# A change to a kernel

A Trainium2 kernel in Tile for eight cores. Each change is traced through the code before it is run; then its result is given, and at the end why.

## The inputs

From the reference program:

~~~python
kernel_name = 'mk_adaln_d2_jaxref_r8_d7e0b1'
~~~

The reference program's inputs, by name, type and shape, before any split over the cores:

~~~text
L0_attn_x: bfloat16 [1, 2048, 128]
L0_attn_W_q: bfloat16 [128, 128]
L0_attn_W_dkv: bfloat16 [128, 32]
L0_attn_W_uk: bfloat16 [32, 128]
L0_attn_W_uv: bfloat16 [32, 128]
L0_attn_W_o: bfloat16 [128, 128]
L0_attn_ln_gamma: bfloat16 [32]
L0_attn_ln_beta: bfloat16 [32]
L0_ffn_Wr: bfloat16 [8, 128]
L0_ffn_W1: bfloat16 [8, 128, 512]
L0_ffn_W2: bfloat16 [8, 512, 128]
L0_c: bfloat16 [1, 128]
L0_wmod: bfloat16 [128, 768]
L1_attn_Wq: bfloat16 [16, 8, 8]
L1_attn_Wk: bfloat16 [16, 8, 8]
L1_attn_Wv: bfloat16 [16, 8, 8]
L1_attn_Wo: bfloat16 [128, 128]
L1_ffn_gate_w: bfloat16 [8, 128]
L1_ffn_expert_gate: bfloat16 [8, 352, 128]
L1_ffn_expert_up: bfloat16 [8, 352, 128]
L1_ffn_expert_down: bfloat16 [8, 128, 352]
L1_ffn_shared_gate: bfloat16 [352, 128]
L1_ffn_shared_up: bfloat16 [352, 128]
L1_ffn_shared_down: bfloat16 [128, 352]
L1_c: bfloat16 [1, 128]
L1_wmod: bfloat16 [128, 768]
~~~

## The kernel

This version passes the check below. Parts that the changes do not touch are left out, as marked.

~~~python
import math
from contextlib import ExitStack, nullcontext
import numpy as np
import concourse.bass as bass
import concourse.tile as tile
from concourse import mybir
FP32 = mybir.dt.float32
FP16 = mybir.dt.float16
BF16 = mybir.dt.bfloat16
U32 = mybir.dt.uint32
I32 = mybir.dt.int32
AF = mybir.ActivationFunctionType
ALU = mybir.AluOpType
AX = mybir.AxisListType
T, D, H, HD, NC = 2048, 128, 16, 8, 8
Q = T // NC
EPS = 1e-5
GROUPS = [list(range(8))]
BIG = -30000.0
ALL = ("core_a", "core_b", "hbm")
def input_shard_spec():
    return {f"L1_ffn_expert_{n}": (ALL, None, None) for n in ("gate", "up", "down")}
def _tables():
# ... lines 24 to 28 left out
    for c in range(NC):
        pos = (8 * np.arange(Q) + c).astype(np.float32)
        for p in range(128):
            d = p % 16
            if d < 8:
                ang = (pos * inv[d % 4]).astype(np.float32)
                rope[c, p, 0] = np.cos(ang) * s4
                rope[c, p, 1] = np.sin(ang) * s4 * (-1.0 if d < 4 else 1.0)
        for k in range(128):
            r, i = k // 16, k % 16
            seg = i + (1 if r > c else 0)
            for g in range(4):
                amask[c, 32 * g + seg, k] = 1.0
        for p in range(128):
            col[c, p, (p // 16) % 2] = 1.0
            col[c, p, 4] = 1.0 if p % 16 == 8 else 0.0
        for c2 in range(NC):
            col[c, :, 8 + c2] = 1.0 if c2 < c else 0.0
            col[c, :, 16 + c2] = 0.0
    bmask = np.zeros((128, 2, 32), np.float16)
    for g in range(4):
        for r in range(17):
            for j in range(16):
                bmask[32 * g + r, 0, j] = BIG if r > j else 0.0
                bmask[32 * g + r, 1, j] = BIG
                bmask[32 * g + r, 1, 16 + j] = BIG if r > j else 0.0
    bd = np.zeros((128, 16), np.float32)
    for p in range(128):
        bd[p, p // 8] = 1.0
    thr = np.tile(512.0 * np.arange(9, dtype=np.float32)[None], (128, 1))
    iota8 = np.tile(np.arange(8, dtype=np.float32)[None], (128, 1))
    tri = (np.arange(128)[:, None] < np.arange(128)[None, :]).astype(np.float32)
    misc = np.concatenate([bd, thr, iota8, tri, np.eye(128, dtype=np.float32)], axis=1)
    return rope, amask, col, bmask.reshape(128, 64), misc
def kernel(tc, ins, outs):
    nc = tc.nc
# ... lines 65 to 71 left out
    V, S, G, PE = nc.vector, nc.scalar, nc.gpsimd, nc.tensor
    pid = nc.sync.partition_id()
    with ExitStack() as st:
        wp = st.enter_context(tc.tile_pool(name="w", bufs=1))
        sp = st.enter_context(tc.tile_pool(name="s", bufs=2))
        def wt(shape, dt, name):
            return wp.tile(shape, dt, name=name)
# ... lines 79 to 84 left out
        )
        misc = wt([128, 16 + 9 + 8 + 128 + 128], FP32, "misc")
        nc.scalar.dma_start(out=misc[:], in_=misc_d[:, :])
        bd, thr, iota8 = misc[:, 0:16], misc[:, 16:25], misc[:, 25:33]
        tri, idf = misc[:, 33:161], misc[:, 161:289]
        cvec = wt([128, 2], BF16, "cvec")
        for l in range(2):
            nc.scalar.dma_start(out=cvec[:, l : l + 1], in_=ins[f"L{l}_c"][:, :].rearrange("o d -> d o"))
        wmod = [None, None]
        wmod[0] = wt([128, 768], BF16, "wmod0")
        nc.scalar.dma_start(out=wmod[0][:], in_=ins["L0_wmod"][:, :])
# ... lines 96 to 161 left out
        idb = idb_t[:]
        econst = wt([128, 16], FP32, "econst")
        G.memset(econst[:], math.e)
        okcnt = wt([1, 1], I32, "okcnt")
        junk = wt([128, 2], FP32, "junk")
# ... lines 167 to 181 left out
        def silu_cols(l, pool):
            c32 = sp.tile([128, 4], FP32, name="c32")
            V.tensor_copy(c32[:, 0:1], cvec[:, l : l + 1])
            S.activation(c32[:, 1:2], c32[:, 0:1], AF.Exp, scale=-1.0)
            V.tensor_scalar(c32[:, 2:3], c32[:, 1:2], 1.0, None, ALU.add)
            V.reciprocal(c32[:, 3:4], c32[:, 2:3])
            cs = sp.tile([128, 128], FP16, name="cs")
            V.tensor_scalar(cs[:], c32[:, 0:1].to_broadcast([128, 128]), c32[:, 3:4], None, ALU.mult)
            mc = wt([128, 4], FP32, f"mc{l}")
            gr = wt([128, 2, 128], FP32, f"gr{l}")
            ps = pool.tile([128, 512], FP32, name="ps_m", tag="misc")
            for j, k in enumerate((0, 1, 3, 4)):
                PE.matmul(ps[:, j : j + 1], wmod[l][:, 128 * k : 128 * k + 128], cs[:, 0:1], start=True, stop=True)
            for j, k in enumerate((2, 5)):
                PE.matmul(ps[:, 128 + 128 * j : 256 + 128 * j], cs[:], wmod[l][:, 128 * k : 128 * k + 128], start=True, stop=True)
            V.tensor_copy(mc[:], ps[:, 0:4])
            for j in (1, 3):
                V.tensor_scalar(mc[:, j : j + 1], mc[:, j : j + 1], 1.0, None, ALU.add)
            graw = sp.tile([128, 2, 128], FP32, name="graw")
            V.tensor_copy(graw[:], ps[:, 128:384].rearrange("p (a b) -> p a b", a=2))
            sg = sp.tile([128, 2, 128], FP32, name="sgn")
            V.tensor_scalar(sg[:], graw[:], 0.0, 2.0, ALU.is_ge, ALU.mult)
            ng = sp.tile([128, 2, 128], FP32, name="nabs")
            V.tensor_scalar(ng[:], graw[:], -1.0, None, ALU.mult)
            V.tensor_tensor(ng[:], ng[:], graw[:], ALU.max)
            V.tensor_scalar(ng[:], ng[:], 0.25, None, ALU.max)
            V.scalar_tensor_tensor(gr[:], sg[:], -1.0, ng[:], ALU.add, ALU.mult)
            woa = wt([128, 128], FP16, f"woa{l}")
            V.tensor_tensor(woa[:], wo[l][:], gr[:, 0], ALU.mult)
            return mc, gr, woa
        def norm(src, name):
            n, f = src.shape[1], src.shape[2]
            bs = sp.tile([128, 2, 6], FP32, name="bs")
            mv = sp.tile([128, 2, 2], FP32, name="mv")
            for t in range(n):
                V.bn_stats(bs[:, t], src[:, t])
                V.bn_aggr(mv[:, t], bs[:, t])
            rs = sp.tile([128, 2], FP32, name="rs")
            G.tensor_scalar(rs[:], mv[:, :, 1], EPS, None, ALU.add)
            G.tensor_tensor(rs[:], rs[:], nhalf[:], ALU.pow)
            xn = sp.tile([128, n, f], FP32, name=name)
            for t in range(n):
                V.tensor_scalar(xn[:, t], src[:, t], mv[:, t, 0:1], rs[:, t : t + 1], ALU.subtract, ALU.mult)
            return xn
        def ht(xn, mc, j, pool, want32=False, tag2="misc", hfirst=False, **kw):
            ps = [pool.tile([128, 512], FP32, name="ps_t0", tag="misc"), pool.tile([128, 512], FP32, name="ps_t1", tag=tag2, **kw)]
            h = sp.tile([128, Q], FP16, name="hT")
            h32 = sp.tile([128, Q], FP32, name="hT32") if want32 else None
            half = [slice(128 * t, 128 * t + 128) for t in range(2)]
            for t in range(2):
                PE.transpose(ps[t][:, 0:128], xn[:, t], idf)
            bias, scale = mc[:, j : j + 1], mc[:, j + 1 : j + 2]
            if hfirst:
                for out in (h, h32):
                    S.activation(out[:, half[0]], ps[0][:, 0:128], AF.Identity, bias=bias, scale=scale)
                    V.tensor_scalar(out[:, half[1]], ps[1][:, 0:128], scale, bias, ALU.mult, ALU.add)
            elif want32:
                for t in range(2):
                    S.activation(h[:, half[t]], ps[t][:, 0:128], AF.Identity, bias=bias, scale=scale)
                    V.tensor_scalar(h32[:, half[1 - t]], ps[1 - t][:, 0:128], scale, bias, ALU.mult, ALU.add)
            else:
                S.activation(h[:, half[0]], ps[0][:, 0:128], AF.Identity, bias=bias, scale=scale)
                V.tensor_scalar(h[:, half[1]], ps[1][:, 0:128], scale, bias, ALU.mult, ALU.add)
            return h, h32
        kv = wt([128, 3, 8, Q], FP16, "kv")
        kvf = kv[:].rearrange("p h r f -> p h (r f)")
        def perm(ap):
            return ap.rearrange("p (i b) -> p b i", b=16)
        def unp(ap):
            return ap.rearrange("p (b i) -> p b i", i=16)
        def gather(kmine, vmine):
            with tc.collective(replica_groups=GROUPS, shared_outs=[kv[:]], sems=3) as cc:
                srcs = (kmine[:, 0], vmine[:], kmine[:, 1])
                for sem, slot, src in zip(cc.sems, (0, 2, 1), srcs):
                    cc.remote_dma_broadcast_einops(kv[:, slot], src, remote_sem=sem, repeat="R p f -> S p R f")
                for sem, slot in zip(cc.sems, (0, 2, 1)):
                    cc.wait_inc(sem, 16, acquire=[kv[:, slot]])
        def attention(qm, woa, xres, xname, sub=False, warm=None):
            with tc.tile_pool(name="ps_s", bufs=3, space=bass.MemoryType.PSUM) as pss, tc.tile_pool(
                name="ps_a", bufs=1, space=bass.MemoryType.PSUM
            ) as psa:
                acc = psa.tile([128, 2, 16, 9], FP32, name="acc")
                groups = [(f, i, sd) for f in range(2) for sd in range(2) for i in range(2)]
                qe = {}
                def fill(f, sd, unit, q_ap):
                    ps = pss.tile([128, 2, 512], FP32, name="S")
# ... lines 268 to 272 left out
                    def emit():
                        for k, p in enumerate(unit):
                            for e in range(2):
                                for g in range(2):
                                    rows = slice(64 * sd + 32 * g, 64 * sd + 32 * g + 32)
                                    PE.matmul(
                                        views[k][:, g, e],
                                        kvf[rows, f, bass.ds(2 * p + e, 128, 16)],
                                        q_ap[rows, 32 * p : Q],
                                        start=(k == 0 and e == 0),
                                        stop=False,
                                        skip_group_check=True,
                                    )
                                yield
                        for k, p in enumerate(unit):
                            for g in range(2):
                                rows = slice(64 * sd + 32 * g, 64 * sd + 32 * g + 32)
                                PE.matmul(views[k][:, g, :, 0:32], am[rows, :], bm[rows], start=False, stop=True, skip_group_check=True)
                            yield
                    return views, emit()
                def run(*gens):
                    live = list(gens)
                    while live:
                        live = [x for x in live if next(x, 0) is None]
                mxa = {}
                def mfill(n, unit):
                    f, i, sd = groups[n]
                    return fill(f, sd, unit, qm[:, f, i])
                def efill(n, unit):
                    f, i, sd = groups[n]
                    return fill(f, sd, unit, qe[n])
                def mstep(n, unit, views, via_act):
                    for p, ps in zip(unit, views):
                        if p == 0:
                            mxa[n] = sp.tile([128, 2, 2, Q], FP16, name="mx")
                            S.activation(mxa[n][:], ps, AF.Copy)
                            continue
                        a = mxa[n][:, :, :, 32 * p : Q]
                        if via_act and p < 4:
                            cp = sp.tile([128, 2, 2, Q], FP16, name="mcp")
                            S.activation(cp[:, :, :, 32 * p : Q], ps, AF.Copy)
                            ps = cp[:, :, :, 32 * p : Q]
                        V.tensor_tensor(a, ps, a, ALU.max)
                mfs = {}
                def mf_a(n):
                    mfs[n] = mm = sp.tile([128, 2, Q], FP16, name="mm")
                    V.tensor_tensor(mm[:], mxa[n][:, :, 0], mxa[n][:, :, 1], ALU.max)
                def mf_b(n):
                    f, i, sd = groups[n]
                    mm = mfs[n]
                    tp = psa.tile([128, 2, 2, 128], FP16, name="tp")
                    for g in range(2):
                        for t in range(2):
                            PE.transpose(tp[:, t, g], mm[:, g, 128 * t : 128 * t + 128], id16[:])
                    V.tensor_reduce(
                        m16[2 * sd + i][:].rearrange("p t (g c) -> p t g c", g=4)[:, :, 2 * sd : 2 * sd + 2, 16 * i + 8], tp[:], AX.X, ALU.max, negate=True
                    )
                def mf_d(n):
                    f, i, sd = groups[n]
                    tq = psa.tile([128, 2, 2, 128], FP16, name="tp")
                    for t in range(2):
                        PE.transpose(tq[:, 0, t], m16[2 * sd + i][:, t], id16[:])
                    qe[n] = sp.tile([128, Q], FP16, name="qe", bufs=3)
                    V.tensor_tensor(qe[n][:].rearrange("p (t q) -> p t q", t=2), tq[:, 0], qm[:, f, i].rearrange("p (t q) -> p t q", t=2), ALU.add)
                def estep(n, unit, views):
                    pt = pts[n % 2]
                    for p, ps in zip(unit, views):
                        S.activation(pt[:, 2 * p : 2 * p + 2, :, 32 * p : Q].rearrange("p e g q -> p g e q"), ps, AF.Exp)
                def pvstep(n, p):
                    f, i, sd = groups[n]
                    pt = pts[n % 2]
                    for e in range(2):
                        b = 2 * p + e
                        for g in range(2):
                            h = 8 * f + 4 * sd + 2 * g + i
                            for t in range(2):
                                if t == 0 and b >= 8:
                                    continue
                                PE.matmul(
                                    acc[:, t, h],
                                    pt[:, b, g, 128 * t : 128 * t + 128],
                                    vv[:, b, h],
                                    start=(n == 0 and p == 0 and e == 0 and g == 0 and t == 0),
                                    stop=True,
                                    skip_group_check=True,
                                )
                def load_vv():
                    for bq in range(2):
                        tp = pss.tile([128, 2, 512], FP32, name="S")[:].rearrange("p a b -> p (a b)").bitcast(FP16)
                        for bb in range(8):
                            b = 8 * bq + bb
                            PE.transpose(tp[:, 128 * bb : 128 * bb + 128], kvf[:, 2, bass.ds(b, 128, 16)], id16[:])
                        src = tp[:, 0:1024].rearrange("p (b h d) -> p b h d", b=8, h=16)
                        S.activation(vv[:, 8 * bq : 8 * bq + 8, :, 0:8], src, AF.Copy)
                def vv_piece(j):
                    tp = psa.tile([128, 2, 2, 128], FP16, name="tp")[:].rearrange("p a b c -> p (a b) c")
                    for bb in range(4):
                        PE.transpose(tp[:, bb], kvf[:, 2, bass.ds(4 * j + bb, 128, 16)], id16[:])
                    V.tensor_copy(vv[:, 4 * j : 4 * j + 4, :, 0:8], tp.rearrange("p b (h d) -> p b h d", h=16))
                def mfirst(*ns):
                    f, _, sd = groups[ns[0]]
                    ps = pss.tile([128, 2, 512], FP32, name="S")
                    for k, n in enumerate(ns):
                        for t in range(2):
                            for g in range(2):
                                rows = slice(64 * sd + 32 * g, 64 * sd + 32 * g + 32)
                                PE.matmul(
                                    ps[:, g, 256 * k + 128 * t : 256 * k + 128 * t + 128],
                                    qm[rows, f, groups[n][1], 128 * t : 128 * t + 128],
                                    kvf[rows, f, bass.ds(0, 128, 16)],
                                    start=(k == 0 and t == 0),
                                    stop=(t == 1),
                                    skip_group_check=True,
                                )
                    for k, n in enumerate(ns):
                        for g in range(2):
                            rows = slice(64 * sd + 32 * g, 64 * sd + 32 * g + 32)
                            PE.matmul(ps[:, g, 256 * k : 256 * k + 128], bq[rows, :], am[rows, :], start=False, stop=True, skip_group_check=True)
                    for k, n in enumerate(ns):
                        i = groups[n][1]
                        V.tensor_reduce(
                            m16[2 * sd + i][:].rearrange("p t (g c) -> p g t c", g=4)[:, 2 * sd : 2 * sd + 2, :, 16 * i + 8],
                            ps[:, :, 256 * k : 256 * k + 256].rearrange("p g (t k) -> p g t k", t=2),
                            AX.X,
                            ALU.max,
                            negate=True,
                        )
                with tc.manual_schedule() if sub else nullcontext():
                    units = [(0,), (1, 7), (4,), (2, 6), (3, 5)]
                    nu = len(units)
                    if sub:
# ... lines 404 to 408 left out
                        for at, fn, ns in ((2, vv_piece, (0,)), (3, vv_piece, (1,)), (4, mfirst, (1,)), (4, vv_piece, (2,)), (5, mf_d, (1,)), (5, vv_piece, (3,)), (7, mfirst, (2, 3)), (14, mfirst, (4, 5)), (24, mfirst, (6, 7))):
                            hooks.setdefault(at, []).append((fn, ns))
                            if len(ns) == 2:
                                hooks[at + 2] = [(mf_d, (ns[0],))]
                                hooks[at + 3] = [(mf_d, (ns[1],))]
                    else:
                        lag = 10
                        mseq = [(n, u) for n in range(8) for u in units]
                        hooks = {5 * n + k: [(fn, (n,))] for n in range(8) for k, fn in ((4, mf_a), (5, mf_b), (6, mf_d))}
                    eseq = [(n, u) for n in range(8) for u in units]
                    pvlag, npv, done = 2 if sub else 1, 0, {}
                    def quota(k, es):
                        done[es] = done.get(es, 0) + 1
                        return done[es] <= 2
                    for ms in range(len(eseq) + lag + pvlag):
                        es = ms - lag
# ... lines 425 to 445 left out
                if sub:
                    okv = sp.tile([128, 2, 2, 16], FP32, name="okv")
                    V.tensor_scalar(okv[:, 0], acc[:, :, :, 8], 1e30, None, ALU.is_le)
                    V.tensor_scalar(okv[:, 1], acc[:, :, :, 8], 1e-25, None, ALU.is_ge)
                    okr = sp.tile([128, 1], FP32, name="okr")
                    V.tensor_reduce(okr[:], okv[:].rearrange("p a t h -> p (a t h)"), AX.X, ALU.min)
                    okp = psa.tile([128, 2, 2, 128], FP16, name="tp")[:].rearrange("p a b c -> p (a b c)").bitcast(FP32)
                    PE.matmul(okp[0:1, 0:1], okr[:], ones32[:, 0:1], start=True, stop=True)
                    V.tensor_copy(okcnt[:], okp[0:1, 0:1])
                li = sp.tile([128, 2, 16], FP32, name="li")
                V.reciprocal(li[:], acc[:, :, :, 8])
                o = sp.tile([128, 2, 16, 8], FP16, name="o")
                for t in range(2):
                    V.tensor_tensor(o[:, t], acc[:, t, :, 0:8], li[:, t].unsqueeze(2).to_broadcast([128, 16, 8]), ALU.mult)
                tp = psa.tile([128, 2, 2, 128], FP16, name="tp")
                for t in range(2):
                    PE.transpose(tp[:, 0, t], o[:, t].rearrange("p h d -> p (h d)"), id16[:])
                ot = sp.tile([128, 2, 128], FP16, name="ot")
                V.tensor_copy(ot[:], tp[:, 0])
                ps = pss.tile([128, 2, 512], FP32, name="S")
# ... lines 466 to 470 left out
        def mask_q(qr, qm):
            for i in range(2):
                V.tensor_scalar(qm[:, :, i], qr[:], col[:, i : i + 1], None, ALU.mult)
        def top2(lg, name):
            mx = sp.tile([128, 2, 8], FP32, name="t2v")
            ix = sp.tile([128, 2, 8], U32, name="t2i")
            for t in range(2):
                V.max(mx[:, t], lg[:, t])
                V.max_index(ix[:, t], mx[:, t], lg[:, t])
            ixf = sp.tile([128, 2, 8], FP32, name="t2f")
            V.tensor_copy(ixf[:], ix[:])
            oh = sp.tile([128, 2, 2, 8], FP32, name=name)
            V.tensor_tensor(
                oh[:],
                iota8.unsqueeze(1).unsqueeze(1).to_broadcast([128, 2, 2, 8]),
                ixf[:].rearrange("p t k -> p k t")[:, 0:2].unsqueeze(3).to_broadcast([128, 2, 2, 8]),
                ALU.is_equal,
            )
            return oh, mx
        def router_w(l, pool):
            r16 = sp.tile([8, 128], FP32, name="r32")
            V.tensor_copy(r16[:], rt[l][:])
            ps = pool.tile([128, 512], FP32, name="ps_r", tag="misc")
            PE.transpose(ps[:, 0:8], r16[:], idf[0:8, 0:8])
            rT = wt([128, 8], FP32, f"rT{l}")
            V.tensor_copy(rT[:], ps[:, 0:8])
            return rT
        with tc.tile_pool(name="ps0", bufs=2, space=bass.MemoryType.PSUM) as p0:
# ... lines 499 to 501 left out
            pl = p0.tile([128, 512], FP32, name="pl", tag="misc")
            for t in range(2):
                PE.matmul(pl[:, 32 * t : 32 * t + 32], h[:, 128 * t : 128 * t + 128], wdkv[:], start=True, stop=True)
            lat = sp.tile([128, 2, 32], FP32, name="lat")
            V.tensor_copy(lat[:], pl[:, 0:64].rearrange("p (t f) -> p t f", t=2))
            latn = norm(lat[:], "latn")
            plt = p0.tile([128, 512], FP32, name="plt", tag="misc")
            for t in range(2):
                PE.transpose(plt[0:32, 128 * t : 128 * t + 128], latn[:, t], idf)
            lng32 = sp.tile([32, 2], FP32, name="lng32")
            V.tensor_copy(lng32[:], lng[:])
            latT = sp.tile([32, Q], FP16, name="latT")
            V.tensor_scalar(latT[:], plt[0:32, 0:Q], lng32[:, 0:1], lng32[:, 1:2], ALU.mult, ALU.add)
            def rope_proj(wa, src, out, addc):
                t1 = sp.tile([128, 2, Q], FP32, name="rp1")
                t2 = sp.tile([128, 2, Q], FP32, name="rp2")
                for a, tt in ((0, t1), (1, t2)):
                    pk = p0.tile([128, 512], FP32, name="pk", tag="misc")
# ... lines 520 to 529 left out
                if addc is None:
                    V.tensor_tensor(out[:], t1[:], t2[:], ALU.add)
                else:
                    for f in range(2):
                        V.scalar_tensor_tensor(perm(out[:, f]), unp(t1[:, f]), addc, unp(t2[:, f]), ALU.add, ALU.add)
            kmine = wt([128, 2, Q], FP16, "kmine")
            rope_proj(wka, latT, kmine, col[:, 4:5])
            pv = p0.tile([128, 512], FP32, name="pv", tag="misc")
            PE.matmul(pv[:, 0:Q], wuv[:], latT[:], start=True, stop=True)
            vmine = wt([128, Q], FP16, "vmine")
            S.activation(perm(vmine[:]), unp(pv[:, 0:Q]), AF.Copy)
            gather(kmine, vmine)
            qr = sp.tile([128, 2, Q], FP16, name="qr")
            rope_proj(wqa, h, qr, None)
            qm = wt([128, 2, 2, Q], FP16, "qm")
            mask_q(qr, qm)
            mc1, gr1, woa1 = silu_cols(1, p0)
            rT0 = router_w(0, p0)
            rT1 = router_w(1, p0)
# ... lines 549 to 551 left out
        for j in range(3):
            for f in range(2):
                G.tensor_tensor(
                    wbd[:, j, f, :, 0:8],
                    wqkv1[:, j].unsqueeze(1).to_broadcast([128, 8, 8]),
                    bd[:, 8 * f : 8 * f + 8].unsqueeze(2).to_broadcast([128, 8, 8]),
                    ALU.mult,
                )
        wsh = wt([128, 3, 384], FP16, "wsh")
# ... lines 561 to 565 left out
        with tc.tile_pool(name="psw", bufs=2, space=bass.MemoryType.PSUM) as pw:
            for j, dst in ((1, wmy), (0, wsh)):
                for k, n in enumerate(("gate", "up")):
                    ra, rb = raw[n]
                    ps = pw.tile([128, 1024], BF16, name="wtp")
                    for c in range(2):
                        PE.transpose(ps[:, 128 * c : 128 * c + 128], ra[:, j, c], idb)
                    PE.transpose(ps[:, 256:352], rb[:, j], idb[0:96, 0:96])
                    S.activation(dst[:, k, 0:352], ps[:, 0:352], AF.Copy)
                ps = pw.tile([128, 1024], BF16, name="wtp")
                for c in range(3):
                    w = 128 if c < 2 else 96
                    PE.transpose(ps[0:w, 128 * c : 128 * c + 128], rdn[:, j, 128 * c : 128 * c + w], idb)
                V.tensor_tensor(
                    dst[:, 2, 0:256].rearrange("p (c d) -> p c d", c=2),
                    ps[:, 0:256].rearrange("p (c d) -> p c d", c=2),
                    gr1[:, 1].unsqueeze(1).to_broadcast([128, 2, 128]),
                    ALU.mult,
                )
                V.tensor_tensor(dst[0:96, 2, 256:384], ps[0:96, 256:384], gr1[0:96, 1], ALU.mult)
        with tc.collective(replica_groups=GROUPS, shared_outs=[wex[:]], sems=1) as cc:
            cc.remote_dma_broadcast_einops(wex[:], wmy[:], remote_sem=cc.sems[0], repeat="R p k f -> S p R k f")
# ... lines 588 to 590 left out
        for e in range(8):
            G.tensor_tensor(w2g[:, e], w2[:, e], gr0[:, 1].unsqueeze(1).to_broadcast([128, 4, 128]), ALU.mult)
        x1 = attention(qm, woa0, x, "x1", warm=AF.Gelu)
        gT = {}
        with tc.tile_pool(name="ps1", bufs=1, space=bass.MemoryType.PSUM) as p1:
            xn = norm(x1[:], "xn")
            h, h32 = ht(xn, mc0, 2, p1, want32=True, tag2="hp", bufs=3)
            oha = wt([128, 8, 2, 8], FP32, "oha")
            yps = [p1.tile([128, 2, 2, 128], FP32, name=f"yp{j}") for j in range(4)]
            wgt = sp.tile([128, 2, 2], FP32, name="wgt")
            acts = {}
            def l0_up(e):
                acts[e] = sp.tile([128, 4, Q], BF16, name="act0", bufs=3)
                for cpair in range(2):
                    hp = p1.tile([128, 512], FP32, name="hp", bufs=3)
                    for c2 in range(2):
                        c = 2 * cpair + c2
                        PE.matmul(hp[:, Q * c2 : Q * c2 + Q], w1[:, e, 128 * c : 128 * c + 128], h[:], start=True, stop=True)
                    S.activation(acts[e][:, 2 * cpair : 2 * cpair + 2], hp[:].rearrange("p (c q) -> p c q", c=2), AF.Gelu)
            def l0_down(e):
                for t in range(2):
                    for c in range(4):
                        PE.matmul(
                            yps[e // 2][:, e % 2, t],
                            acts[e][:, c, 128 * t : 128 * t + 128],
                            w2g[:, e, c],
                            start=(e % 2 == 0 and t == 0 and c == 0),
                            stop=(c == 3),
                            skip_group_check=True,
                        )
            def route():
                lgp = p1.tile([128, 512], FP32, name="lgp", tag="misc")
                for t in range(2):
                    PE.matmul(lgp[:, 8 * t : 8 * t + 8], h32[:, 128 * t : 128 * t + 128], rT0[:], start=True, stop=True)
                lg = sp.tile([128, 2, 8], FP32, name="lg")
                V.tensor_copy(lg[:], lgp[:, 0:16].rearrange("p (t e) -> p t e", t=2))
                oh, mx = top2(lg, "oh0")
                ohs = sp.tile([128, 2, 8], FP32, name="ohs")
                V.tensor_tensor(ohs[:], oh[:, 0], oh[:, 1], ALU.add)
                with tc.collective(replica_groups=GROUPS, shared_outs=[oha[:]], sems=1) as cc:
                    cc.remote_dma_broadcast_einops(
# ... lines 632 to 637 left out
                dv = sp.tile([128, 2], FP32, name="dv")
                V.tensor_tensor(dv[:], mx[:, :, 1], mx[:, :, 0], ALU.subtract)
                G.tensor_tensor(dv[:], econst[:, 0:2], dv[:], ALU.pow)
                ds1 = sp.tile([128, 2], FP32, name="ds1")
                V.tensor_scalar(ds1[:], dv[:], 1.0, None, ALU.add)
                V.reciprocal(wgt[:, 0], ds1[:])
                V.tensor_tensor(wgt[:, 1], wgt[:, 0], dv[:], ALU.mult)
                return oh
            def positions(oh):
                tot = sp.tile([128, 2, 8], FP32, name="tot")
                V.tensor_reduce(tot[:], oha[:].rearrange("p r t e -> p t e r"), AX.X, ALU.add)
                les = sp.tile([128, 8, 2, 8], FP32, name="les")
                V.tensor_tensor(
                    les[:].rearrange("p r t e -> p r (t e)"),
                    oha[:].rearrange("p r t e -> p r (t e)"),
                    col[:, 8:16].unsqueeze(2).to_broadcast([128, 8, 16]),
                    ALU.mult,
                )
                lsum = sp.tile([128, 2, 8], FP32, name="lsum")
                V.tensor_reduce(lsum[:], les[:].rearrange("p r t e -> p t e r"), AX.X, ALU.add)
                rk = p1.tile([128, 512], FP32, name="rk", tag="misc")
                totf = tot[:].rearrange("p t e -> p (t e)")
                PE.matmul(rk[:, 32:48], ones32[:], totf, start=True, stop=True)
                PE.matmul(rk[:, 0:16], tri, totf, start=True, stop=True)
                cn = sp.tile([128, 8, 2], FP32, name="cn")
                V.tensor_copy(cn[:], rk[:, 32:48].rearrange("p (t e) -> p e t", t=2))
                rp = sp.tile([128, 2, 8], FP32, name="rp")
                V.tensor_tensor(rp[:], rk[:, 0:16].rearrange("p (t e) -> p t e", t=2), lsum[:], ALU.add)
                sc = sp.tile([128, 8, 2], FP32, name="scn")
                cnf = cn[:].rearrange("p e t -> p (e t)")
                V.tensor_tensor_scan(sc[:].rearrange("p e t -> p (e t)"), cnf, cnf, 0.0, ALU.add, ALU.bypass)
                V.tensor_tensor(rp[:], rp[:], cn[:].rearrange("p e t -> p t e"), ALU.subtract)
                V.tensor_tensor(rp[:], rp[:], sc[:].rearrange("p e t -> p t e"), ALU.add)
                pm = sp.tile([128, 2, 2, 8], FP32, name="pm")
                V.tensor_tensor(pm[:], rp[:].unsqueeze(1).to_broadcast([128, 2, 2, 8]), oh[:], ALU.mult)
                pos = sp.tile([128, 4], FP32, name="pos")
                V.tensor_reduce(pos[:], pm[:].rearrange("p k t e -> p (k t) e"), AX.X, ALU.add)
                ge = sp.tile([128, 4, 9], FP32, name="ge")
                V.tensor_tensor(
                    ge[:], thr.unsqueeze(1).to_broadcast([128, 4, 9]), pos[:].unsqueeze(2).to_broadcast([128, 4, 9]), ALU.is_le
                )
                dd = sp.tile([128, 2, 2, 8], FP32, name="dd")
                ddf = dd[:].rearrange("p k t e -> p (k t) e")
                V.tensor_tensor(ddf, ge[:, :, 0:8], ge[:, :, 1:9], ALU.subtract)
                V.tensor_tensor(ddf, ddf, wgt[:].rearrange("p k t -> p (k t)").unsqueeze(2).to_broadcast([128, 4, 8]), ALU.mult)
                cw = sp.tile([128, 2, 8], FP32, name="cw")
                V.tensor_tensor(cw[:], dd[:, 0], dd[:, 1], ALU.add)
                return cw
            x2 = wt([128, 2, D], FP32, "x2")
            def l0_add(j, cw):
                for e in (2 * j, 2 * j + 1):
                    for t in range(2):
                        V.scalar_tensor_tensor(
                            x2[:, t], yps[j][:, e % 2, t], cw[:, t, e : e + 1], (x1 if e == 0 else x2)[:, t], ALU.mult, ALU.add
                        )
            with tc.manual_schedule():
                l0_up(0)
                oh = route()
                for e in range(1, 8):
                    l0_up(e)
                    l0_down(e - 1)
                    if e == 3:
                        cw = positions(oh)
                        l0_add(0, cw)
                    if e == 4:
                        l0_add(1, cw)
                    if e == 6:
                        l0_add(2, cw)
                S.activation(junk[:, 0:1], acts[7][:, 3, Q - 1 : Q], AF.Exp)
                l0_down(7)
                l0_add(3, cw)
        with tc.tile_pool(name="ps2", bufs=2, space=bass.MemoryType.PSUM) as p2:
            xn = norm(x2[:], "xn")
            h, _ = ht(xn, mc1, 0, p2)
            pk = p2.tile([128, 512], FP32, name="pk1", tag="misc")
            for f in range(2):
                PE.matmul(pk[:, Q * f : Q * f + Q], wbd[:, 1, f].rearrange("p h d -> p (h d)"), h[:], start=True, stop=True)
            for f in range(2):
                S.activation(perm(kmine[:, f]), unp(pk[:, Q * f : Q * f + Q]), AF.Identity, bias=col[:, 4:5])
            pv = p2.tile([128, 512], FP32, name="pv1", tag="misc")
            PE.matmul(pv[:, 0:Q], wvb[:].rearrange("p h d -> p (h d)"), h[:], start=True, stop=True)
            V.tensor_copy(perm(vmine[:]), unp(pv[:, 0:Q]))
            gather(kmine, vmine)
            pq = p2.tile([128, 512], FP32, name="pq1", tag="misc")
            for f in range(2):
                PE.matmul(pq[:, Q * f : Q * f + Q], wbd[:, 0, f].rearrange("p h d -> p (h d)"), h[:], start=True, stop=True)
            qr = sp.tile([128, 2, Q], FP16, name="qr")
            S.activation(qr[:], pq[:].rearrange("p (f q) -> p f q", f=2), AF.Copy, scale=8.0**-0.5)
            mask_q(qr, qm)
        fin = wt([128, 2, D], BF16, "fin")
        def tail(sub, xname):
            x3 = attention(qm, woa1, x2, xname, sub=sub, warm=AF.Silu)
            with tc.tile_pool(name="ps3", bufs=1, space=bass.MemoryType.PSUM) as p3:
                xn = norm(x3[:], "xn")
                h, h32 = ht(xn, mc1, 2, p3, want32=True, tag2="yp1", hfirst=True)
                lg = sp.tile([128, 2, 8], FP32, name="lg")
                cw = sp.tile([128, 2, 9], FP32, name="cw1")
                ex = sp.tile([128, 2, 8], FP32, name="ex")
                yacc = [None, None]
                acts, ups, sgs = {}, {}, {}
                def weights(e):
                    return wsh[:] if e == 0 else wex[:, e - 1]
                def l1_gate(e):
                    w = weights(e)
                    sgs[e] = sp.tile([128, 3, Q], BF16, name="sg1")
                    gp = p3.tile([128, 3, Q], FP32, name="gp", bufs=1)
                    ups[e] = up = p3.tile([128, 3, Q], FP32, name="up", bufs=2)
                    for k, dst in ((0, gp), (1, up)):
                        for c in range(3):
                            PE.matmul(dst[:, c], w[:, k, 128 * c : 128 * c + 128], h[:], start=True, stop=True, skip_group_check=True)
                    S.activation(sgs[e][:], gp[:], AF.Silu)
                def l1_mul(e):
                    acts[e] = sp.tile([128, 3, Q], BF16, name="act1", bufs=3)
                    V.tensor_tensor(acts[e][:], ups[e][:], sgs[e][:], ALU.mult)
                yps = {}
                def l1_down(e):
                    w = weights(e)
                    yps[e] = p3.tile([128, 512], FP32, name="yp1")[:, 0:256].rearrange("p (t d) -> p t d", t=2)
                    for t in range(2):
                        for c in range(3):
                            PE.matmul(
                                yps[e][:, t],
                                acts[e][:, c, 128 * t : 128 * t + 128],
                                w[:, 2, 128 * c : 128 * c + 128],
                                start=(c == 0),
                                stop=(c == 2),
                                skip_group_check=True,
                            )
                def l1_add(e):
                    for t in range(2):
                        ny = fin[:, t] if e == 8 else sp.tile([128, 128], FP32, name=f"ya{t}")[:]
                        if e == 0:
                            V.tensor_tensor(ny, yps[e][:, t], x3[:, t], ALU.add)
                        else:
                            V.scalar_tensor_tensor(ny, yps[e][:, t], cw[:, t, e : e + 1], yacc[t], ALU.mult, ALU.add)
                        yacc[t] = ny
                def route_a():
                    lgp = p3.tile([128, 512], FP32, name="lgp", tag="misc")
                    for t in range(2):
                        PE.matmul(lgp[:, 8 * t : 8 * t + 8], h32[:, 128 * t : 128 * t + 128], rT1[:], start=True, stop=True)
                    V.tensor_copy(lg[:], lgp[:, 0:16].rearrange("p (t e) -> p t e", t=2))
                    nmx = sp.tile([128, 2], FP32, name="nmx")
                    V.tensor_reduce(nmx[:], lg[:], AX.X, ALU.max, negate=True)
                    V.tensor_tensor(ex[:], lg[:], nmx[:].unsqueeze(2).to_broadcast([128, 2, 8]), ALU.add)
                    exf = ex[:].rearrange("p t e -> p (t e)")
                    G.tensor_tensor(exf, econst[:], exf, ALU.pow)
                def route_b():
                    sm = sp.tile([128, 2], FP32, name="sm")
                    V.tensor_reduce(sm[:], ex[:], AX.X, ALU.add)
                    V.reciprocal(sm[:], sm[:])
                    V.tensor_tensor(ex[:], ex[:], sm[:].unsqueeze(2).to_broadcast([128, 2, 8]), ALU.mult)
                    return top2(ex, "oh1")
                def route_c(oh, mx):
                    tw = sp.tile([128, 2], FP32, name="tw")
                    V.scalar_tensor_tensor(tw[:], mx[:, :, 0], 1e-20, mx[:, :, 1], ALU.add, ALU.add)
                    V.tensor_tensor(oh[:, 0], oh[:, 0], oh[:, 1], ALU.add)
                    V.reciprocal(tw[:], tw[:])
                    V.tensor_tensor(oh[:, 0], oh[:, 0], ex[:], ALU.mult)
                    V.tensor_tensor(cw[:, :, 1:9], oh[:, 0], tw[:].unsqueeze(2).to_broadcast([128, 2, 8]), ALU.mult)
                with tc.manual_schedule():
                    for e in range(9):
                        l1_gate(e)
                        if e == 0:
                            route_a()
                        l1_mul(e)
                        if e == 1:
                            om = route_b()
                        if e == 2:
                            route_c(*om)
                        if e > 0:
                            l1_down(e - 1)
                        if e > 1:
                            l1_add(e - 2)
                    l1_add(7)
                    l1_down(8)
                    l1_add(8)
        tail(True, "x3")
        cnt = nc.values_load(okcnt[0:1, 0:1], min_val=0, max_val=128, skip_runtime_bounds_check_because="a count of 128 partitions")
        with tc.If(cnt < 128):
            tail(False, "x3b")
        fall = wt([128, 2, 8, D], BF16, "fall")
        with tc.collective(replica_groups=GROUPS, shared_outs=[fall[:]], sems=1) as cc:
            cc.remote_dma_broadcast_einops(fall[:], fin[:], remote_sem=cc.sems[0], repeat="R p t f -> S p t R f")
            cc.wait_inc(cc.sems[0], 16, acquire=[fall[:]])
        nc.sync.dma_start(
            out=outs[0][:, :, :].rearrange("o (t i r) d -> i (o t) r d", t=2, i=128, r=8), in_=fall[:]
        )
~~~

## The check

Each version is built for the chip and then run in the instruction-level simulator with its race detector on. The run must end, and the outputs must be finite and agree with the reference within bounds. A version can fail by a data race, a semaphore race, a deadlock, NaN or inf, wrong values, a read of memory that it has not written, or a refusal by the build. The simulator fills memory that was never written with NaN and refuses most reads of bytes that still belong to an earlier tile. Tile gives a tile its slot at its first write; tiles of one tag take their slots in the order in which the code first writes them, while other ready work may be reordered; a deadlock over slots is found when the kernel is built.

## Change 1, to the kernel above

~~~diff
--- before.py
+++ after.py
@@ -223,8 +223,8 @@
             for t in range(n):
                 V.tensor_scalar(xn[:, t], src[:, t], mv[:, t, 0:1], rs[:, t : t + 1], ALU.subtract, ALU.mult)
             return xn
-        def ht(xn, mc, j, pool, want32=False, tag2="misc", hfirst=False, **kw):
-            ps = [pool.tile([128, 512], FP32, name="ps_t0", tag="misc"), pool.tile([128, 512], FP32, name="ps_t1", tag=tag2, **kw)]
+        def ht(xn, mc, j, pool, want32=False, tag1="misc", tag2="misc", hfirst=False, **kw):
+            ps = [pool.tile([128, 512], FP32, name="ps_t0", tag=tag1, **(kw if tag1 == tag2 else {})), pool.tile([128, 512], FP32, name="ps_t1", tag=tag2, **kw)]
             h = sp.tile([128, Q], FP16, name="hT")
             h32 = sp.tile([128, Q], FP32, name="hT32") if want32 else None
             half = [slice(128 * t, 128 * t + 128) for t in range(2)]
@@ -729,7 +729,7 @@
             x3 = attention(qm, woa1, x2, xname, sub=sub, warm=AF.Silu)
             with tc.tile_pool(name="ps3", bufs=1, space=bass.MemoryType.PSUM) as p3:
                 xn = norm(x3[:], "xn")
-                h, h32 = ht(xn, mc1, 2, p3, want32=True, tag2="yp1", hfirst=True)
+                h, h32 = ht(xn, mc1, 2, p3, want32=True, tag1="yp1", tag2="yp1", hfirst=True, bufs=2)
                 lg = sp.tile([128, 2, 8], FP32, name="lg")
                 cw = sp.tile([128, 2, 9], FP32, name="cw1")
                 ex = sp.tile([128, 2, 8], FP32, name="ex")
@@ -748,11 +748,12 @@
                     S.activation(sgs[e][:], gp[:], AF.Silu)
                 def l1_mul(e):
                     acts[e] = sp.tile([128, 3, Q], BF16, name="act1", bufs=3)
-                    V.tensor_tensor(acts[e][:], ups[e][:], sgs[e][:], ALU.mult)
+                    V.tensor_tensor(acts[e][:, 0:2], ups[e][:, 0:2], sgs[e][:, 0:2], ALU.mult)
+                    G.tensor_tensor(acts[e][:, 2], ups[e][:, 2], sgs[e][:, 2], ALU.mult)
                 yps = {}
                 def l1_down(e):
                     w = weights(e)
-                    yps[e] = p3.tile([128, 512], FP32, name="yp1")[:, 0:256].rearrange("p (t d) -> p t d", t=2)
+                    yps[e] = p3.tile([128, 512], FP32, name="yp1", bufs=2)[:, 0:256].rearrange("p (t d) -> p t d", t=2)
                     for t in range(2):
                         for c in range(3):
                             PE.matmul(
@@ -769,45 +770,51 @@
                         if e == 0:
                             V.tensor_tensor(ny, yps[e][:, t], x3[:, t], ALU.add)
                         else:
-                            V.scalar_tensor_tensor(ny, yps[e][:, t], cw[:, t, e : e + 1], yacc[t], ALU.mult, ALU.add)
+                            (V, G)[t].scalar_tensor_tensor(ny, yps[e][:, t], cw[:, t, e : e + 1], yacc[t], ALU.mult, ALU.add)
                         yacc[t] = ny
-                def route_a():
-                    lgp = p3.tile([128, 512], FP32, name="lgp", tag="misc")
+                def logits():
+                    lgp = p3.tile([128, 512], FP32, name="lgp", tag="yp1", bufs=2)
                     for t in range(2):
                         PE.matmul(lgp[:, 8 * t : 8 * t + 8], h32[:, 128 * t : 128 * t + 128], rT1[:], start=True, stop=True)
+                    return lgp
+                def route_a(lgp):
                     V.tensor_copy(lg[:], lgp[:, 0:16].rearrange("p (t e) -> p t e", t=2))
                     nmx = sp.tile([128, 2], FP32, name="nmx")
-                    V.tensor_reduce(nmx[:], lg[:], AX.X, ALU.max, negate=True)
-                    V.tensor_tensor(ex[:], lg[:], nmx[:].unsqueeze(2).to_broadcast([128, 2, 8]), ALU.add)
-                    exf = ex[:].rearrange("p t e -> p (t e)")
-                    G.tensor_tensor(exf, econst[:], exf, ALU.pow)
-                def route_b():
+                    V.tensor_reduce(nmx[:], lg[:], AX.X, ALU.max)
+                    V.tensor_tensor(ex[:], lg[:], nmx[:].unsqueeze(2).to_broadcast([128, 2, 8]), ALU.subtract)
+                    th = sp.tile([128, 2, 8], FP32, name="th")
+                    S.activation(th[:], ex[:], AF.Tanh, scale=0.5)
+                    oh, _ = top2(lg, "oh1")
+                    V.tensor_tensor(oh[:, 0], oh[:, 0], oh[:, 1], ALU.add)
+                    return oh, th
+                def route_b(oh, th):
+                    num = sp.tile([128, 2, 8], FP32, name="num")
+                    V.tensor_scalar(num[:], th[:], 1.0, None, ALU.add)
+                    V.tensor_scalar(th[:], th[:], -1.0, 1.0, ALU.mult, ALU.add)
+                    V.reciprocal(th[:], th[:])
+                    V.tensor_tensor(ex[:], num[:], th[:], ALU.mult)
                     sm = sp.tile([128, 2], FP32, name="sm")
+                    V.tensor_tensor(num[:], oh[:, 0], ex[:], ALU.mult)
                     V.tensor_reduce(sm[:], ex[:], AX.X, ALU.add)
-                    V.reciprocal(sm[:], sm[:])
-                    V.tensor_tensor(ex[:], ex[:], sm[:].unsqueeze(2).to_broadcast([128, 2, 8]), ALU.mult)
-                    return top2(ex, "oh1")
-                def route_c(oh, mx):
                     tw = sp.tile([128, 2], FP32, name="tw")
-                    V.scalar_tensor_tensor(tw[:], mx[:, :, 0], 1e-20, mx[:, :, 1], ALU.add, ALU.add)
-                    V.tensor_tensor(oh[:, 0], oh[:, 0], oh[:, 1], ALU.add)
+                    V.tensor_reduce(tw[:], num[:], AX.X, ALU.add)
+                    V.scalar_tensor_tensor(tw[:], sm[:], 1e-20, tw[:], ALU.mult, ALU.add)
                     V.reciprocal(tw[:], tw[:])
-                    V.tensor_tensor(oh[:, 0], oh[:, 0], ex[:], ALU.mult)
-                    V.tensor_tensor(cw[:, :, 1:9], oh[:, 0], tw[:].unsqueeze(2).to_broadcast([128, 2, 8]), ALU.mult)
+                    V.tensor_tensor(cw[:, :, 1:9], num[:], tw[:].unsqueeze(2).to_broadcast([128, 2, 8]), ALU.mult)
                 with tc.manual_schedule():
                     for e in range(9):
                         l1_gate(e)
                         if e == 0:
-                            route_a()
+                            lgp = logits()
+                        if e > 1:
+                            l1_add(e - 2)
                         l1_mul(e)
+                        if e == 0:
+                            om = route_a(lgp)
                         if e == 1:
-                            om = route_b()
-                        if e == 2:
-                            route_c(*om)
+                            route_b(*om)
                         if e > 0:
                             l1_down(e - 1)
-                        if e > 1:
-                            l1_add(e - 2)
                     l1_add(7)
                     l1_down(8)
                     l1_add(8)
~~~

### Trace

1. The hunks in order.
 a. `ht` gains `tag1`. The first transpose tile `ps_t0` takes `tag=tag1`, and takes `kw` only when `tag1 == tag2`.
 b. The call in `tail` passes `tag1="yp1", tag2="yp1", bufs=2`, so both transpose tiles sit in PSUM tag `yp1` of pool `ps3`.
 c. `l1_mul` is split: columns 0:2 of `ups[e]` on `V`, column 2 on `G`. `yp1` in `l1_down` gets `bufs=2`.
 d. `l1_add` runs t = 0 on `V` and t = 1 on `G` for e > 0. It touches `yps[e][:, t]`, `cw`, `yacc[t]` and `ya{t}` or `fin`.
 e. `route_a` is split into `logits` (PSUM tile `lgp`, now tag `yp1`) and `route_a(lgp)`, with new SBUF tile `th`. `ex` becomes a difference, then a ratio of tanh terms.
 f. `route_b` takes in the old `route_c`, with a new tile `num`.
 g. The loop order changes: `l1_add(e - 2)` comes before `l1_mul(e)`, and `route_a` after `l1_mul(0)`.

2. Hunks a and b: does `ps3` still fit 8 banks? `gp` is [128, 3, 256] FP32, 3 × 256 × 4 = 3072 B per partition, so 2 banks with bufs=1. `up` is the same size with bufs=2, so 4 banks. `yp1` is 512 × 4 = 2048 B, 1 bank × 2 = 2. Tag `misc` is no longer used here, since `ps_t0` and `lgp` both moved. The sum is 2 + 4 + 2 = 8, exactly the partition's eight banks. Before, `misc` 1 + `yp1` 1 + 6 was also 8. Space closes.

3. The `**kw` in `ht`: the other callers shown use default `tag1="misc"`. The L0 call has `tag2="hp", bufs=3`, where the tags differ, so `ps_t0` gets `{}` as before. The L1 call `ht(xn, mc1, 0, p2)` has both tags `misc`, and `kw` is empty. Nothing changes for them.

4. Can the `yp1` slots deadlock? First writes come in the order ps_t0, ps_t1, lgp, y0, y1, ..., y8 on two slots.
 - lgp needs ps_t0 free. Its readers are the half-0 `S.activation` calls in the `hfirst` branch, which stand before the manual schedule.
 - y0 (`l1_down(0)` at e = 1) needs ps_t1 free, whose readers also belong to `ht`.
 - y1 (e = 2) needs lgp free. Its only reader is the `V.tensor_copy(lg[:], ...)` of `route_a` at e = 0.
 - y2 (e = 3) needs y0 free, and `l1_add(0)` is written at e = 2.
 - Middle trip e = 5: `l1_add(3)` comes first, then `l1_down(4)` needs y2, read by `l1_add(2)` at e = 4.
 - Last: e = 8 writes y7 after `l1_add(6)`, needing y5, added at e = 7. Then `l1_add(7)`, and `l1_down(8)` needs y6, already added. No cycle forms.

5. `up` has two slots. `l1_gate(2)` needs `ups[0]` released, and both halves of `l1_mul(0)` are written at e = 0. `l1_gate(8)` needs `ups[6]`, multiplied at e = 6. `act1` has three slots: `l1_mul(3)` needs `acts[0]`, read by `l1_down(0)` at e = 1. These order correctly provided the instructions are themselves legal.

6. Hunk c: is each new operand legal for its engine? The added line is `G.tensor_tensor(acts[e][:, 2], ups[e][:, 2], sgs[e][:, 2], ALU.mult)`. `G` is `nc.gpsimd`. `acts[e]` and `sgs[e]` come from `sp`, which is SBUF. `ups[e]` is `p3.tile([128, 3, Q], FP32, name="up", bufs=2)`, and `p3` is opened with `space=bass.MemoryType.PSUM`; `PE.matmul(dst[:, c], ...)` writes it. So in0 of a GpSimd instruction is a PSUM operand. On PSUM, the Trainium skill states that GpSimd can neither read nor write it, and that any GpSimd op with a PSUM operand fails the back end's verifier. No copy to SBUF stands between: `ups[e] = up` is the very tile. The engine is named explicitly with `nc.gpsimd`, so automatic engine choice cannot route it elsewhere. This happens at the first trip, e = 0, and on all nine trips. This is a failure.

7. Hunk d: `(V, G)[t].scalar_tensor_tensor(ny, yps[e][:, t], cw[:, t, e : e + 1], yacc[t], ...)` with t = 1 selects `G`. `yps[e]` is a view of `p3.tile([128, 512], FP32, name="yp1", bufs=2)`, PSUM again. For e = 1 to 8 that makes eight more GpSimd reads of PSUM. The other operands (`cw`, `yacc[1]`, `ya1` or `fin[:, 1]`) are SBUF. The same illegality stands a second time.

8. As a contrast, older `G` lines: `G.tensor_scalar(rs[:], mv[:, :, 1], ...)`, `w2g`, `wbd` and `dv` take SBUF operands throughout, so in the printed lines these two are the only GpSimd readers of PSUM.

9. Hunk e arithmetic: is `ex` still the softmax numerator? With x = lg − max ≤ 0 and th = tanh(x/2), `num` = 1 + th and `th` becomes 1/(1 − th). Their product is (1 + th)/(1 − th) = e^x. The denominator lies in [1, 2), so no division by zero arises. At x = 0 the value is 1, so the sum is at least 1.

10. Hunk f: the old weight was p_k / (p_1 + p_2 + 1e-20), with p = ex/sum. The new one is ex_k / (ex_1 + ex_2 + 1e-20·sum), the same quotient. `num` is first 1 + th, then is rewritten as `oh[:, 0] * ex` after `ex` is formed; both are on `V` and tracked by Tile. `top2(lg, ...)` selects the same indices, since softmax is monotone.

11. Hunk g: who writes `cw` before its first read? `l1_add(0)` at e = 2 takes the e == 0 branch without `cw`. `l1_add(1)` at e = 3 reads `cw[:, :, 1:2]`, written by `route_b` at e = 1 over columns 1:9. Column 0 is never read. `th` is written by the ACT Tanh at e = 0 before `route_b`. Its function change from Silu may cost a table load.

12. Weighing: slots, space, arithmetic and read-before-write all close. Steps 6 and 7 are certain on every schedule and are met before any simulation: GpSimd instructions with PSUM inputs. The second `tail(False, ...)` repeats them. The forecast is a refusal by the build, on the `G.tensor_tensor` in `l1_mul` first.

Verdict before the run: the build refuses it (chance of passing: 3 in 100).

### Result

The version was refused by the build.

~~~text
ValueError: I-3348 (InstTensorTensor): ins[0], tensor 'up_3335', is in PSUM, which the Pool engine (nc.gpsimd) cannot read or write, and the compiler refuses it. Issue this instruction on nc.vector or nc.scalar, or give it a tensor in SBUF
~~~

## Trying a fix

Steps 6 and 7 found this fault. The message's ins[0], 'up_3335', is the PSUM tile `ups[e]` of step 6, read by InstTensorTensor I-3348 on Pool. Both GpSimd readers need an engine that reaches PSUM; `V` gives it without another tile, and step 7's line, not yet named, is mended too.

~~~diff
--- before.py
+++ after.py
@@ -749,6 +749,5 @@
                 def l1_mul(e):
                     acts[e] = sp.tile([128, 3, Q], BF16, name="act1", bufs=3)
-                    V.tensor_tensor(acts[e][:, 0:2], ups[e][:, 0:2], sgs[e][:, 0:2], ALU.mult)
-                    G.tensor_tensor(acts[e][:, 2], ups[e][:, 2], sgs[e][:, 2], ALU.mult)
+                    V.tensor_tensor(acts[e][:], ups[e][:], sgs[e][:], ALU.mult)
                 yps = {}
                 def l1_down(e):
@@ -771,5 +770,5 @@
                             V.tensor_tensor(ny, yps[e][:, t], x3[:, t], ALU.add)
                         else:
-                            (V, G)[t].scalar_tensor_tensor(ny, yps[e][:, t], cw[:, t, e : e + 1], yacc[t], ALU.mult, ALU.add)
+                            V.scalar_tensor_tensor(ny, yps[e][:, t], cw[:, t, e : e + 1], yacc[t], ALU.mult, ALU.add)
                         yacc[t] = ny
                 def logits():
~~~

With both lines on `V`, each takes one PSUM input and the rest from SBUF, which is legal. The PSUM total stays at 2 + 4 + 2 = 8 banks, and every `yp1` slot is released before its next writer in program order. What remains is what the refusal hid: the small new tiles `th` and `num`, and the accuracy of the tanh form of the exponential for very negative arguments. Both look small, so a pass is likely. Chance of passing: 88 in 100.

The patched version passed the check.

The patched version passes, which confirms that the refusal came from Pool reading PSUM and that nothing it hid that the patched version keeps fails the check; it was not run on a chip. The two hunks were not tested apart, so no run refused the `l1_add` line by itself. The patch cures the fault and adds no explicit wait or dependency; the moved work only joins the queue of `V`. It gives up the change's sharing of the multiplication and the t = 1 addition with `G`, and keeps the rest.

## Why change 1 failed

The deciding rule is in the message: the Pool engine can neither read nor write PSUM. The Trainium skill's page on PSUM states the same. Before the change, the whole multiplication in `l1_mul` and both additions in `l1_add` were issued on `V`, which may read PSUM, and the printed `G` lines took only SBUF operands.

On a chip. The build refuses this version, so no program exists and nothing reaches a chip.

The trace in hindsight. The forecast of a refusal was right. Step 6 decided it, down to the input in0, and the result confirms that step. Step 7's second fault, eight Pool reads of `yps[e][:, t]` for e = 1 to 8 in each traced `tail`, was never named by the build; the patched version does not have it. The refusal tested nothing of the slot, arithmetic and first-read checks in steps 2 to 5 and 9 to 11. The patched version keeps the lines they cover, apart from the `l1_mul` split, which is joined again on `V`, and the engine of the t = 1 addition, and its pass agrees with them. The deciding step did not rest on left-out lines.

To carry over. When a change moves an operation, or part of one, to `nc.gpsimd`, trace every operand, the output included, back to the pool that made its tile, and count an operand in PSUM as a refusal. The data must be in SBUF for that instruction, for example through a copy out of PSUM on `V` or `S`.
